# A change to a kernel

A Trainium2 kernel in raw Bass. Each change is traced through the code before it is run; then its result is given, and at the end why.

## The inputs

From the reference program:

~~~python
kernel_name = 'mk_gnn_resnorm_d1_gnn_r8_b42399'
_drawn_inputs = setup_inputs
def setup_inputs(seed: int=0):
    np.random.seed(seed)
    _w = jnp.asarray
    def _rec_inputs():
        import jax
        import jax.numpy as jnp
        _gk = jax.random.key(seed)
        x = -0.000202 + 1 * jax.random.normal(jax.random.fold_in(_gk, 1), (12500, 128), jnp.float32)
        _s = jax.random.randint(jax.random.fold_in(_gk, 2), (200000,), 0, 12500, jnp.int32)
        _d = jax.random.randint(jax.random.fold_in(_gk, 3), (200000,), 0, 12500, jnp.int32)
        _loop = jnp.arange(12500, dtype=jnp.int32)
        src = jnp.concatenate([_s, _d, _loop])
        dst = jnp.concatenate([_d, _s, _loop])
        _o = jnp.argsort(dst, stable=True)
        src = src[_o]
        dst = dst[_o]
        return (x, src, dst)
    x, src, dst = _rec_inputs()
    def _L0_gnn_setup():
        import jax, jax.numpy as jnp
        import numpy as np
        N_NODES = 6250
        N_EDGES = 100000
        IN_FEAT = 128
        OUT_FEAT = 128
        key = jax.random.key(seed)
        ks = jax.random.split(key, 9)
        s = 1.0 / np.sqrt(IN_FEAT)
        return {'x': jax.random.normal(ks[0], (N_NODES, IN_FEAT), dtype=jnp.float32), 'src': jax.random.randint(ks[1], (N_EDGES,), 0, N_NODES), 'dst': jax.random.randint(ks[2], (N_EDGES,), 0, N_NODES), 'W1': jax.random.uniform(ks[3], (IN_FEAT, OUT_FEAT), jnp.float32, -s, s), 'b1': jax.random.uniform(ks[4], (OUT_FEAT,), jnp.float32, -s, s), 'W2': jax.random.uniform(ks[5], (OUT_FEAT, 1), jnp.float32, -s, s), 'b2': jax.random.uniform(ks[6], (1,), jnp.float32, -s, s), 'W4': jax.random.uniform(ks[7], (IN_FEAT, OUT_FEAT), jnp.float32, -s, s), 'b4': jax.random.uniform(ks[8], (OUT_FEAT,), jnp.float32, -s, s)}
    _L0_gnn_all = _L0_gnn_setup()
    _L0_gnn_in = {k: v for k, v in _L0_gnn_all.items() if k in ('W1', 'b1', 'W2', 'b2', 'W4', 'b4')}
    del _L0_gnn_all
    return {'x': x, 'src': src, 'dst': dst, 'L0_gnn_W1': _L0_gnn_in['W1'], 'L0_gnn_b1': _L0_gnn_in['b1'], 'L0_gnn_W2': _L0_gnn_in['W2'], 'L0_gnn_b2': _L0_gnn_in['b2'], 'L0_gnn_W4': _L0_gnn_in['W4'], 'L0_gnn_b4': _L0_gnn_in['b4']}
def setup_inputs(seed=0):
    import zlib
    import numpy as np
    out = dict(_drawn_inputs(seed))
    spreads = {}
    factors = {'L0_gnn_b1': 26.638}
    for name, (base, spread) in spreads.items():
        noise = np.random.default_rng([zlib.crc32(name.encode()), seed]).standard_normal(out[name].shape)
        drawn = base * np.exp(spread * noise) if base else spread * noise
        out[name] = jnp.asarray(drawn.astype(out[name].dtype))
    for name, factor in factors.items():
        out[name] = (out[name] * factor).astype(out[name].dtype)
    return out
~~~

## The kernel

This version passes the check below. Parts that the changes do not touch are left out, as marked.

~~~python
import concourse.bass as bass
from concourse import mybir
from contextlib import ExitStack
FP32 = mybir.dt.float32
BF16 = mybir.dt.bfloat16
I32 = mybir.dt.int32
ALU = mybir.AluOpType
ACT = mybir.ActivationFunctionType
AX = mybir.AxisListType
P = 128
F = 128
EPS = 1e-5
ROUND = 12582912.0
BT = 7
NB = 4
K = BT * NB
CHUNK = K * P
BATCH = BT * P
NEAR = 42
WK = 3 * NEAR
SW = F + 2
RB = 6
SB = 3
SLOTS = 4
DB = 2
HELD = 21
EARLY = 3
PACE = {10: 12, 13: 18, 16: 24}
PAIRS = (BT + 1) // 2
STEPS = 4
GT = 4
COLS = 8
BANKS = 6
STAGES = 4
GU = 4
ZR = 10
class Sizes:
    def __init__(self, nodes, edges):
# ... lines 39 to 49 left out
        self.last_base = nodes - P
        self.gp = max(n for n in range(1, P) if edges % (n * GU) == 0 and nodes % (n * GU) == 0)
        self.edge_turns = edges // (self.gp * GU)
        self.node_tiles = nodes // self.gp
# ... lines 54 to 56 left out
        self.held = [(h + 1) * self.batches // (HELD + 1) for h in range(HELD)]
        assert min(b - a for a, b in zip([0] + self.held, self.held)) > PAIRS * STEPS and self.groups > 16
class Chain:
    def __init__(self, eng, sem, before):
        self.eng, self.sem, self.count = eng, sem, before
    def __call__(self, ins):
        ins.then_inc(self.sem, 1)
        self.count = self.count + 1
        self.eng.wait_ge(self.sem, self.count)
def wait(eng, sem, value):
    if value > 0:
        eng.wait_ge(sem, value)
def build(nc, x, src, dst, W1, b1, W2, b2, W4, b4, x_cols, x_turned, src_tiles, dst_tiles, firsts, out):
    z = Sizes(x.shape[0], src.shape[0])
    with ExitStack() as ctx:
        def sb(name, shape, dt=FP32):
            return ctx.enter_context(nc.sbuf_tensor(name, shape, dt))
        def ps(name, shape, dt=FP32):
            return ctx.enter_context(nc.psum_tensor(name, shape, dt))
        def sem(name):
            return ctx.enter_context(nc.semaphore(name))
        def sems(name, n):
            return [sem(f"{name}{i}") for i in range(n)]
        acc = nc.dram_tensor("acc", (z.nodes + P, F + 1), FP32, kind="Internal").ap()
        table = nc.dram_tensor("table", (z.nodes, 2 * F), FP32, kind="Internal").ap()
        parts_of = nc.dram_tensor("parts_of", (SLOTS, 3 * P, F), BF16, kind="Internal").ap()
        w14 = sb("w14", [P, 2 * F])
        w2 = sb("w2", [P, 1])
        w2_rows = sb("w2_rows", [P, F])
        b1_col = sb("b1_col", [P, 1])
        b1_rows = sb("b1_rows", [P, F])
        b2_col = sb("b2_col", [P, 1])
        b4_rows = sb("b4_rows", [P, F])
        ones_col = sb("ones_col", [P, 1])
        ident = sb("ident", [P, P])
# ... lines 92 to 95 left out
        before = sb("before", [P, P])
# ... lines 97 to 114 left out
        hot_ne = sb("hot_ne", [P, 2, BATCH], BF16)
        hot_en = sb("hot_en", [P, SB, BT, P])
        diff = sb("diff", [P, BT, F])
        logit = sb("logit", [P, 2, BT])
        scaled_x = sb("scaled_x", [P, SB, BT, SW])
        window = sb("window", [P, 3, F])
        winT = sb("winT", [P, 2, P])
        lin = sb("lin", [P, 3, F])
        own = sb("own", [P, F])
        rest = sb("rest", [P, F])
        stage = sb("stage", [P, 2, 3, F], BF16)
        carry_sel = sb("carry_sel", [P, 2, P])
        sums = sb("sums", [P, SW])
        sw1 = sb("sw1", [P, 1])
        mix = sb("mix", [P, F])
# ... lines 130 to 142 left out
        def in_arena(n):
            lo = taken[0]
            taken[0] = lo + n
            assert taken[0] <= RB * BT * 2 * F
            return arena[:, lo:lo + n]
        dst_at = in_arena(z.tiles).bitcast(I32)
        first_i = in_arena(z.batches + 1).bitcast(I32)
# ... lines 150 to 154 left out
        g_src = in_arena(1).bitcast(I32)
        g_dst = in_arena(1).bitcast(I32)
        g_xs = in_arena(F)
        g_xd = in_arena(F)
        g_theta = in_arena(F)
        g_thetaT = in_arena(P)
        g_hidden = in_arena(P)
        g_wgt = in_arena(1)
        g_dst_f = in_arena(1)
        g_same = in_arena(P)
        g_earlier = in_arena(P)
        g_dup = in_arena(1)
        g_shift = in_arena(1)
        g_to_f = in_arena(1)
        g_to = in_arena(1).bitcast(I32)
        g_terms = in_arena(F + 1)
        g_rows = in_arena(F + 1)
        g_acc = in_arena(F + 1)
        g_x = in_arena(F)
        g_xT = in_arena(P)
        g_lin = in_arena(F)
        g_mix = in_arena(F)
        ps_z = [ps(f"ps_z{n}", [P, 2 * GT, F]) for n in range(2)]
        ps_sum = ps("ps_sum", [P, 512])
        ps_win = ps("ps_win", [P, 512])
        ps_log = ps("ps_log", [P, 512])
        ps_hid = ps("ps_hid", [P, 512])
        ps_col = ps_log[:, P:2 * P]
        ps_base = ps_log[:, 2 * P:2 * P + z.chunks]
        ps_near = ps_win[:, 0:z.batches + 1]
        ps_group = [ps_z[0][:, 0:GT, :], ps_z[0][:, GT:2 * GT, :], ps_z[1][:, 0:GT, :], ps_z[1][:, GT:2 * GT, :]] + [
            bank[:, :].rearrange("p (t f) -> p t f", f=F) for bank in (ps_hid, ps_sum)]
        ps_rel = [ps_z[n][:, 0:GT, :].rearrange("p t f -> p (t f)") for n in range(2)]
        def ps_wgt(g):
            lo = (g % 2) * BT
            return ps_log[:, lo:lo + tiles_of(g)]
        const_in = sem("const_in")
        w_in = sem("w_in")
        iota_done = sem("iota_done")
        const_chain = sem("const_chain")
        const_done = sem("const_done")
        src_in = sems("src_in", EARLY + 1)
        dst_in = sem("dst_in")
        first_in = sem("first_in")
        base_chain = sem("base_chain")
        base_ready = sem("base_ready")
        rel_ready = sem("rel_ready")
        group_in = sems("group_in", COLS)
        turned = sem("turned")
        turn_copied = sem("turn_copied")
        table_out = sems("table_out", STAGES)
        window_in = sems("window_in", 3)
        win_ready = sem("win_ready")
        own_ready = sem("own_ready")
        win_read = sem("win_read")
        high_ready = sem("high_ready")
        rest_ready = sem("rest_ready")
# ... lines 212 to 233 left out
        summed = sem("summed")
        sums_out = sem("sums_out")
        carry_ready = sem("carry_ready")
        rows_chain = sem("rows_chain")
# ... lines 238 to 258 left out
        (g_theta_ready, g_thetaT_ready, g_thetaT_copied, g_hid_ready, g_relu_ready, g_logit_ready,
         g_wgt_ready, g_terms_ready, g_dst_ready, g_spread, g_same_ready, g_to_ready, g_sum_ready,
         g_rows_ready, g_xT_ready, g_xT_copied, g_lin_ready, g_y_ready, g_chain, gn_chain) = [
            sem(name) for name in (
# ... lines 263 to 265 left out
                "g_xT_copied", "g_lin_ready", "g_y_ready", "g_chain", "gn_chain")]
        last_chunk = z.chunks - 1
        all_batches = z.batches + 1
        first_tiles = RB * BT
        def chunk_of(g):
            return min(g // NB, last_chunk)
        def chunk_and_place(g):
            return chunk_of(g), g - chunk_of(g) * NB
        def end_of(c):
            return all_batches if c == last_chunk else (c + 1) * NB
        def tiles_of(g):
            return z.tail_tiles if g == z.batches else BT
        held_no = {g: h for h, g in enumerate(z.held)}
        ringed = [g for g in range(all_batches) if g not in held_no]
        place = {g: n for n, g in enumerate(ringed)}
        def slot_of(g):
            return (place[g] % RB) * BT
        def landed(g):
            return 16 * (BT * (place[g] // RB) + tiles_of(g))
        def held_step(g):
            for h, at in enumerate(z.held):
                n = g - (z.held[h - 1] + 1 if h else 0)
                if g < at:
                    return (h, n // STEPS, n % STEPS) if 0 <= n < PAIRS * STEPS else None
            return None
        def pair(q):
            return range(2 * q, min(BT, 2 * q + 2))
        def wait_for_table(eng):
            for s in range(STAGES):
                eng.wait_ge(table_out[s], 16 * len(range(s, z.groups, STAGES)))
            eng.wait_ge(x_copied, 16 * z.groups)
        def by_chunk(a, k):
            return a[:, 0:z.chunks * k].rearrange("p (c k) -> p c k", k=k)
        def by_batch(a):
            return a[:, 0:z.chunks * K].rearrange("p (c k) -> p c k", k=BT)
        def spread_over(a, n, k):
            return a[:, 0:n].rearrange("p (c a) -> p c a", a=1).to_broadcast([P, n, k])
        def place_bases(dve):
            v = nc.vector
            link = Chain(dve, base_chain, 0)
            dve.wait_ge(first_in, 16)
            n, c = z.batches, z.chunks
            link(v.tensor_scalar(base_i[:, :], by_chunk(first_i, NB)[:, :, 0], z.last_base, None, ALU.min))
            v.tensor_tensor(by_chunk(near_off, NB), by_chunk(first_i, NB), spread_over(base_i, c, NB), ALU.subtract)
            link(v.tensor_tensor(near_off[:, n:n + 1], first_i[:, n:n + 1], base_i[:, c - 1:c], ALU.subtract))
            link(v.tensor_scalar(near_off[:, :], near_off[:, :], 0.0, float(P - NEAR), ALU.max, ALU.min))
            link(v.tensor_scalar(near_row[:, :], near_off[:, :], 3.0, None, ALU.mult))
            v.tensor_copy(base_f[:, :], base_i[:, :]).then_inc(base_ready, 1)
            dve.wait_ge(base_ready, 1)
            v.tensor_tensor(by_chunk(neg_ids, NB), by_chunk(near_off, NB), spread_over(base_f, c, NB), ALU.add)
            link(v.tensor_tensor(neg_ids[:, n:n + 1], near_off[:, n:n + 1], base_f[:, c - 1:c], ALU.add))
            v.tensor_scalar(neg_ids[:, :], neg_ids[:, :], node_no[:, :], -1.0, ALU.add, ALU.mult).then_inc(base_ready, 1)
            v.tensor_copy(ps_base, base_f[:, :]).then_inc(base_ready, 1)
            v.tensor_copy(ps_near, near_off[:, :]).then_inc(base_ready, 1)
            link(v.tensor_tensor(step[:, 1:c], base_f[:, 0:c - 1], base_f[:, 1:c], ALU.subtract))
        def place_rel(dve):
            v = nc.vector
            dve.wait_ge(dst_in, 16)
            dve.wait_ge(base_ready, 4)
            lo = z.chunks * K
            v.tensor_tensor(by_chunk(rel, K), by_chunk(dst_at, K), spread_over(ps_base, z.chunks, K), ALU.subtract)
            v.tensor_tensor(rel[:, lo:z.tiles], dst_at[:, lo:z.tiles],
                            base_i[:, last_chunk:z.chunks].to_broadcast([P, z.tiles - lo]), ALU.subtract)\
                .then_inc(rel_ready, 1)
            dve.wait_ge(rel_ready, 1)
        def in_table(a, k):
            return a.rearrange("(p i) f -> p i f", i=z.each)[:, k * GT:(k + 1) * GT, :]
        def load_group(sp, k):
            s = k % COLS
            sp.dma_start(group_cols[:, s, :, :], x_turned[:, k * GT:(k + 1) * GT, :]).then_inc(group_in[s], 16)
        def copy_x(sp, k):
            each = z.nodes // z.groups
            sp.dma_start(table[k * each:(k + 1) * each, F:2 * F], x[k * each:(k + 1) * each, :]).then_inc(x_copied, 16)
        def project_group(pe, k):
            s, bank = k % COLS, ps_group[k % BANKS]
            pe.wait_ge(group_in[s], 16 * (k // COLS + 1))
            wait(pe, turn_copied, k - BANKS + 1)
            for t in range(GT):
                last = nc.tensor.matmul(bank[0:z.tp, t, :], group_cols[:, s, t, :], w14[:, 0:F],
                                        start=True, stop=True)
            last.then_inc(turned, 1)
        def copy_group(act, k):
            s = k % STAGES
            act.wait_ge(turned, k + 1)
            wait(act, table_out[s], 16 * (k // STAGES))
            act.sem_inc(act_gate, 1)
            nc.scalar.copy(group_u[0:z.tp, s, :, :], ps_group[k % BANKS][0:z.tp, :, :]).then_inc(turn_copied, 1)
            act.wait_ge(turn_copied, k + 1)
            act.dma_start(in_table(table, k)[:, :, 0:F], group_u[0:z.tp, s, :, :]).then_inc(table_out[s], 16)
        def turn_held(pe, h, q):
            pe.wait_ge(held_in, 16 * BT * HELD)
            wait(pe, held_u_copied, h * PAIRS + q)
            for t, e in enumerate(pair(q)):
                last = nc.tensor.transpose(ps_hid[:, t * P:(t + 1) * P], held_x[:, h * BT + e, :], ident[:, :])
            last.then_inc(heldT_ready, 1)
        def copy_heldT(act, h, q):
            n = len(pair(q))
            act.wait_ge(heldT_ready, h * PAIRS + q + 1)
            wait(act, held_u_ready, h * PAIRS + q)
            nc.scalar.copy(held_xT[:, 0:n, :], ps_hid[:, 0:n * P].rearrange("p (t e) -> p t e", e=P))\
                .then_inc(heldT_copied, 1)
        def project_held(pe, h, q):
            pe.wait_ge(heldT_copied, h * PAIRS + q + 1)
            for t, e in enumerate(pair(q)):
                last = nc.tensor.matmul(ps_hid[:, (2 + t) * P:(3 + t) * P], held_xT[:, t, :], w14[:, 0:F],
                                        start=True, stop=True)
            last.then_inc(held_u_ready, 1)
        def copy_held(act, h, q):
            n = len(pair(q))
            act.wait_ge(held_u_ready, h * PAIRS + q + 1)
            if h:
                act.wait_ge(z_read, z.held[h - 1] + 1)
            nc.scalar.copy(held_u[:, 2 * q:2 * q + n, :],
                           ps_hid[:, 2 * P:(2 + n) * P].rearrange("p (t f) -> p t f", f=F)).then_inc(held_u_copied, 1)
        def load_parts(sp, g):
            buf = g % (2 * NB)
            row = sp.value_load(near_row[0:1, g:g + 1], min_val=0, max_val=3 * (P - NEAR))
            sp.dma_start(parts[0:WK, buf, :], parts_of[chunk_of(g) % SLOTS, bass.ds(row, WK), :])\
                .then_inc(parts_in[buf], 16)
        def store_parts(sp, c):
            sp.wait_ge(low_ready, c + 1)
            sp.sem_inc(sp_gate, 1)
            sp.dma_start(parts_of[c % SLOTS, :, :].rearrange("(p m) f -> p m f", m=3), stage[:, c % 2, :, :])\
                .then_inc(parts_out[c % 2], 16)
            if 0 < c < last_chunk:
                wait(sp, rows_done, c - 1)
                sp.wait_ge(win_ready, c)
                sp.sem_inc(sp_gate, 1)
                load_window(sp, c + 1)
            sp.wait_ge(parts_out[c % 2], 16 * (c // 2 + 1))
            sp.sem_inc(sp_gate, 1)
            for g in range(c * NB, end_of(c)):
                load_parts(sp, g)
        def load_window(sp, c):
            base = sp.value_load(base_i[0:1, c:c + 1], min_val=0, max_val=z.last_base)
            sp.dma_start(winT[:, c % 2, :], x_cols[:, bass.ds(base, P)]).then_inc(window_in[c % 3], 16)
            sp.dma_start(window[:, c % 3, :], x[bass.ds(base, P), :]).then_inc(window_in[c % 3], 16)
        def store_result(sp, c):
            sp.wait_ge(y_ready, c + 1)
            if c:
                sp.wait_ge(y_out[(c - 1) % 2], 16 * ((c - 1) // 2 + 1))
            sp.sem_inc(sp_gate, 1)
            base = sp.value_load(base_i[0:1, c:c + 1], min_val=0, max_val=z.last_base)
            sp.dma_start(out[bass.ds(base, P), :], yout[:, c % 2, :]).then_inc(y_out[c % 2], 16)
        def load_src(sp, lo, hi, to):
            sp.dma_start(src_at[:, lo:hi], src_tiles[:, lo:hi]).then_inc(to, 16)
        def windows_sync(sp):
            for h in range(EARLY):
                load_src(sp, z.held[h] * BT, z.held[h] * BT + BT, src_in[h])
            sp.dma_start(first_i[:, :], firsts.rearrange("(a b) -> a b", a=1).to_broadcast([P, all_batches]))\
                .then_inc(first_in, 16)
            for to, what in ((w14[:, 0:F], W1), (w14[:, F:2 * F], W4)):
                sp.dma_start(to, what).then_inc(w_in, 16)
            for k in range(COLS):
                load_group(sp, k)
            for h in range(EARLY + 1):
                lo = z.held[h - 1] * BT + BT if h else 0
                load_src(sp, lo, z.held[h] * BT if h < EARLY else z.tiles, src_in[EARLY])
            for to, what in ((w2[:, :], W2),
                             (b1_rows[:, :], b1.rearrange("(a o) -> a o", a=1).to_broadcast([P, F])),
                             (b4_rows[:, :], b4.rearrange("(a o) -> a o", a=1).to_broadcast([P, F])),
                             (w2_rows[:, :], W2.rearrange("f a -> a f").to_broadcast([P, F])),
                             (b1_col[:, :], b1.rearrange("(p a) -> p a", a=1)),
# ... lines 429 to 441 left out
            store_parts(sp, 0)
            for c in range(last_chunk + 1):
                if c < last_chunk:
                    store_parts(sp, c + 1)
                if c:
                    store_result(sp, c - 1)
            store_result(sp, last_chunk)
            for q in range(2):
                sp.wait_ge(y_out[q], 16 * len(range(q, last_chunk + 1, 2)))
            sp.sem_inc(sp_gate, 1)
        def windows_gpsimd(pool):
            for h, g in enumerate(z.held):
                if h <= EARLY:
                    pool.wait_ge(src_in[h], 16 if h < EARLY else 16 * (EARLY + 1))
                    pool.sem_inc(pool_gate, 1)
                if h in PACE:
# ... lines 458 to 464 left out
            pool.sem_inc(pool_gate, 1)
            for n, g in enumerate(ringed):
                if n >= RB:
                    pool.wait_ge(scaled, ringed[n - RB] + 1)
                    pool.sem_inc(pool_gate, 1)
                if n >= 2:
                    pool.wait_ge(z_ready, ringed[n - 2] + 1)
                for t in range(tiles_of(g)):
                    ids = bass.IndirectOffsetOnAxis(ap=src_at[:, g * BT + t:g * BT + t + 1], axis=0)
                    nc.gpsimd.indirect_dma_start(gath[:, slot_of(g) + t, :], None, table, ids)\
                        .then_inc(gathered[place[g] % RB], 16)
        def windows_tensor(pe):
            def own_side(g):
                b, buf = g % 2, g % (2 * NB)
                wait(pe, relu_ready, g - 1)
                pe.wait_ge(parts_in[buf], 16 * (g // (2 * NB) + 1))
                pe.wait_ge(hot_ready, g + 1)
                for t in range(tiles_of(g)):
                    last = nc.tensor.matmul(ps_z[b][:, t, :], hot_ne[0:WK, b, t * P:(t + 1) * P],
                                            parts[0:WK, buf, :], start=True, stop=True)
                last.then_inc(z_ready, 1)
            def carry(c):
                pe.wait_ge(carry_ready, c)
                pe.wait_ge(sums_out, c)
                nc.tensor.matmul(ps_sum[:, 0:SW], carry_sel[:, c % 2, :], sums[:, :], start=True, stop=False)
            def add_up(g):
                b = g % SB
                stop = g + 1 == end_of(chunk_of(g))
                pe.wait_ge(hot_en_ready, g + 1)
                pe.wait_ge(scaled, g + 1)
                pe.wait_ge(wgt_col_ready, g + 1)
                for t in range(tiles_of(g)):
                    last = nc.tensor.matmul(ps_sum[:, 0:SW], hot_en[:, b, t, :], scaled_x[:, b, t, :],
                                            start=(g == 0 and t == 0), stop=(stop and t == tiles_of(g) - 1))
                last.then_inc(summed, 1)
            def project_window(c):
                pe.wait_ge(window_in[c % 3], 32 * (c // 3 + 1))
                wait(pe, win_read, c)
                nc.tensor.matmul(ps_win[:, 0:2 * F], winT[:, c % 2, :], w14[:, :], start=True, stop=True)\
                    .then_inc(win_ready, 1)
            pe.wait_ge(w_in, 16 * 2)
            for k in range(z.groups):
                project_group(pe, k)
                if k == z.groups // 2:
                    pe.wait_ge(judged, 1)
                    project_window(0)
            pe.wait_ge(turn_copied, z.groups)
            check_tensor(pe)
            for g in range(2):
                own_side(g)
            project_window(1)
            for g in range(all_batches):
                c, j = chunk_and_place(g)
                if g + 2 < all_batches:
                    own_side(g + 2)
                if j == 2 and c + 2 <= last_chunk:
                    project_window(c + 2)
                if j == 0 and c:
                    carry(c)
                add_up(g)
                if held_step(g):
                    h, q, step_no = held_step(g)
                    if step_no == 0:
                        turn_held(pe, h, q)
                    if step_no == 2:
                        project_held(pe, h, q)
        def windows_scalar(act):
            def load_dst_rows(p):
                lo, hi = p * DB * BATCH, min(z.edges, (p + 1) * DB * BATCH)
                nc.scalar.dma_start(dst_rows[0:WK, p % 2, 0:hi - lo],
                                    dst[lo:hi].rearrange("(a e) -> a e", a=1).to_broadcast([WK, hi - lo]))\
                    .then_inc(rows_of_dst_in[p % 2], 16)
            def distance(g):
                b, p, lo = g % 2, g // DB, g % DB * BATCH
                n = tiles_of(g) * P if g < z.batches else z.left
                wait(act, hot_ready, g - 1)
                act.wait_ge(rows_of_dst_in[p % 2], 16 * (p // 2 + 1))
                nc.scalar.activation(away[0:WK, b, 0:n], dst_rows[0:WK, p % 2, lo:lo + n], ACT.Abs,
                                     bias=neg_ids[0:WK, g:g + 1]).then_inc(away_ready, 1)
            def one_hot(g):
                b = g % 2
                n = tiles_of(g) * P if g < z.batches else z.left
                wait(act, z_ready, g - 1)
                act.wait_ge(away_ready, g + 1)
                nc.scalar.activation(hot_ne[0:WK, b, 0:n], away[0:WK, b, 0:n], ACT.Relu, bias=ones_col[0:WK, :],
                                     scale=-1.0).then_inc(hot_ready, 1)
            def gate(g):
                b, n = g % 2, tiles_of(g)
                wait(act, summed, g + 1 - SB)
                act.wait_ge(logit_ready, g + 1)
                nc.scalar.activation(ps_wgt(g), logit[:, b, 0:n], ACT.Sigmoid, bias=b2_col[:, :])\
                    .then_inc(wgt_ready, 1)
                nc.scalar.activation(scaled_x[:, g % SB, 0:n, F], logit[:, b, 0:n], ACT.Sigmoid, bias=b2_col[:, :])\
                    .then_inc(wgt_col_ready, 1)
            def high(c):
                act.wait_ge(own_ready, c + 1)
                wait(act, parts_out[c % 2], 16 * (c // 2))
                nc.scalar.copy(stage[:, c % 2, 0, :], own[:, :]).then_inc(high_ready, 1)
            def mid(c):
                act.wait_ge(rest_ready, c + 1)
                nc.scalar.copy(stage[:, c % 2, 1, :], rest[:, :]).then_inc(mid_ready, 1)
            for p in range(2):
                load_dst_rows(p)
            for k in range(z.groups):
                copy_group(act, k)
                if k == z.groups // 2 + 3:
                    high(0)
                if k == z.groups // 2 + 6:
                    mid(0)
            act.wait_ge(const_in, 16 * 6)
            act.wait_ge(base_ready, 2)
            for g in range(3):
                distance(g)
                one_hot(g)
            load_dst_rows(2)
            for g in range(all_batches):
                c, j = chunk_and_place(g)
                if j == 1 and c < last_chunk:
                    mid(c + 1)
                gate(g)
                if j == 0 and c < last_chunk:
                    high(c + 1)
                if g + 3 < all_batches:
                    distance(g + 3)
                    one_hot(g + 3)
                if g % DB == 0 and g + 3 + DB < all_batches:
                    load_dst_rows((g + 2) // DB + 2)
                if held_step(g):
                    h, q, step_no = held_step(g)
                    if step_no == 1:
                        copy_heldT(act, h, q)
                    if step_no == 3:
                        copy_held(act, h, q)
        def inverse_root(link):
            v = nc.vector
            link(v.tensor_scalar(var[:, :], mv[:, 1:2], EPS, None, ALU.add))
            v.tensor_scalar(neg_half[:, :], var[:, :], -0.5, None, ALU.mult)
            link(v.tensor_scalar(bits[:, :], var[:, :].bitcast(I32), 1, None, ALU.logical_shift_right))
            link(v.tensor_scalar(rstd[:, :].bitcast(I32), bits[:, :], -1.0, float(0x5F3759DF), ALU.mult, ALU.add))
            for _ in range(3):
                link(v.scalar_tensor_tensor(square[:, :], rstd[:, :], rstd[:, :], neg_half[:, :],
                                            ALU.mult, ALU.mult))
                link(v.scalar_tensor_tensor(rstd[:, :], square[:, :], 1.5, rstd[:, :], ALU.add, ALU.mult))
        ROWS, NORM = 4, 9
        def windows_vector(dve):
            v = nc.vector
            def difference(g):
                b, n = g % 2, tiles_of(g)
                dve.wait_ge(z_ready, g + 1)
                if g in held_no:
                    dve.wait_ge(held_u_copied, (held_no[g] + 1) * PAIRS)
                    u = held_u[:, 0:n, :]
                else:
                    dve.wait_ge(gathered[place[g] % RB], landed(g))
                    u = gath[:, slot_of(g):slot_of(g) + n, 0:F]
                v.tensor_tensor(ps_z[b][:, 0:n, :], ps_z[b][:, 0:n, :], u, ALU.subtract).then_inc(z_read, 1)
                dve.wait_ge(z_read, g + 1)
            def weigh(g):
                b, n = g % 2, tiles_of(g)
                wait(dve, logit_ready, g)
                v.scalar_tensor_tensor(diff[:, 0:n, :], ps_z[b][:, 0:n, :], 0.0,
                                       w2_rows[:, :].rearrange("p (a f) -> p a f", a=1).to_broadcast([P, n, F]),
                                       ALU.max, ALU.mult).then_inc(relu_ready, 1)
            def add_logit(g):
                b, n = g % 2, tiles_of(g)
                wait(dve, wgt_col_ready, g - 1)
                dve.wait_ge(relu_ready, g + 1)
                v.tensor_reduce(logit[:, b, 0:n], diff[:, 0:n, :], AX.X, ALU.add).then_inc(logit_ready, 1)
            def one_hot_rows(g):
                b, n, lo = g % SB, tiles_of(g), g * BT
                wait(dve, summed, g + 1 - SB)
                v.tensor_tensor(hot_en[:, b, 0:n, :],
                                ps_col.rearrange("p (a n) -> p a n", a=1).to_broadcast([P, n, P]),
                                rel[:, lo:lo + n].rearrange("p (t a) -> p t a", a=1).to_broadcast([P, n, P]),
                                ALU.is_equal).then_inc(hot_en_ready, 1)
            def scale_rows(g):
                b, n = g % 2, tiles_of(g)
                rows = held_x[:, held_no[g] * BT:held_no[g] * BT + n, :] if g in held_no else \
                    gath[:, slot_of(g):slot_of(g) + n, F:2 * F]
                dve.wait_ge(wgt_ready, g + 1)
                v.tensor_tensor(scaled_x[:, g % SB, 0:n, 0:F], rows,
                                ps_wgt(g).rearrange("p (t a) -> p t a", a=1).to_broadcast([P, n, F]), ALU.mult)\
                    .then_inc(scaled, 1)
            def take_sums(c):
                dve.wait_ge(summed, end_of(c))
                v.tensor_copy(sums[:, :], ps_sum[:, 0:SW]).then_inc(sums_out, 1)
            def take_window(c):
                dve.wait_ge(win_ready, c + 1)
                wait(dve, low_ready, c)
                v.tensor_tensor(own[:, :], ps_win[:, 0:F], b1_rows[:, :], ALU.add).then_inc(own_ready, 1)
                wait(dve, rows_done, c - 2)
                v.tensor_tensor(lin[:, c % 3, :], ps_win[:, F:2 * F], b4_rows[:, :], ALU.add).then_inc(win_read, 1)
            def take_high(c):
                dve.wait_ge(high_ready, c + 1)
                v.tensor_tensor(rest[:, :], own[:, :], stage[:, c % 2, 0, :], ALU.subtract).then_inc(rest_ready, 1)
            def low(c):
                dve.wait_ge(mid_ready, c + 1)
                v.tensor_tensor(stage[:, c % 2, 2, :], rest[:, :], stage[:, c % 2, 1, :], ALU.subtract)\
                    .then_inc(low_ready, 1)
            def select_carry(c):
                v.tensor_scalar(carry_sel[:, c % 2, :], col_minus_row[:, :], step[:, c:c + 1], None,
                                ALU.is_equal).then_inc(carry_ready, 1)
            def finish_rows(c):
                link = Chain(dve, rows_chain, c * ROWS)
                dve.wait_ge(sums_out, c + 1)
                dve.wait_ge(win_read, c + 1)
                link(v.tensor_scalar(sw1[:, :], sums[:, F:F + 1], 1.0, None, ALU.add))
                link(v.scalar_tensor_tensor(mix[:, :], window[:, c % 3, :], sw1[:, :],
                                            sums[:, 0:F], ALU.mult, ALU.subtract))
                v.scalar_tensor_tensor(y[:, :], lin[:, c % 3, :], sums[:, F + 1:F + 2],
                                       mix[:, :], ALU.mult, ALU.add).then_inc(rows_done, 1)
                dve.wait_ge(rows_done, c + 1)
                link(v.bn_stats(stats[:, :], y[:, :]))
                dve.sem_inc(dve_gate, 1)
                link(v.bn_aggr(mv[:, :], stats[:, :]))
            def normalise(c):
                link = Chain(dve, norm_chain, c * NORM)
                inverse_root(link)
                dve.sem_inc(dve_gate, 1)
                wait(dve, y_out[c % 2], 16 * (c // 2))
                v.scalar_tensor_tensor(yout[:, c % 2, :], y[:, :], mv[:, 0:1], rstd[:, :].to_broadcast([P, F]),
                                       ALU.subtract, ALU.mult).then_inc(y_ready, 1)
            def judge(piece):
                lo, full, n = z.chunks * K, z.full_tiles, z.last_rows
                behind = dst_at.bitcast(FP32)
                link = Chain(dve, judge_chain, JUDGE[piece])
                if piece == 0:
                    link(v.memset(extremes[:, :], 0.0))
                    v.tensor_reduce(extremes[:, 0:1], rel[:, 0:full], AX.X, ALU.max)
                    v.tensor_reduce(extremes[:, 1:2], rel[:, 0:full], AX.X, ALU.min)
                    link(v.tensor_copy(extremes[0:n, 2:3], rel[0:n, full:z.tiles]))
                if piece == 1:
                    v.tensor_tensor(by_batch(behind), by_batch(rel), spread_over(ps_near, z.batches, BT), ALU.subtract)
                    link(v.tensor_tensor(behind[:, lo:z.tiles], rel[:, lo:z.tiles],
                                         near_off[:, z.batches:z.batches + 1].to_broadcast([P, z.tiles - lo]),
                                         ALU.subtract))
                if piece == 2:
                    v.tensor_reduce(extremes[:, 3:4], behind[:, 0:full], AX.X, ALU.max)
                    v.tensor_reduce(extremes[:, 4:5], behind[:, 0:full], AX.X, ALU.min)
                    v.tensor_copy(extremes[0:n, 5:6], behind[0:n, full:z.tiles])
                    v.tensor_reduce(extremes[:, 6:7], step[:, 1:z.chunks], AX.X, ALU.max)
                    link(v.tensor_reduce(extremes[:, 7:8], step[:, 1:z.chunks], AX.X, ALU.min))
                if piece == 3:
                    for w, (e, most) in enumerate(((0, P - 1.0), (2, P - 1.0), (3, NEAR - 1.0), (5, NEAR - 1.0), (6, 0.0))):
                        v.tensor_scalar(wrong[:, w:w + 1], extremes[:, e:e + 1], most, None, ALU.is_gt)
                    for w, (e, least) in enumerate(((1, 0.0), (2, 0.0), (4, 0.0), (5, 0.0), (7, -float(P)))):
                        v.tensor_scalar(wrong[:, 5 + w:6 + w], extremes[:, e:e + 1], least, None, ALU.is_lt)
                    v.tensor_scalar(wrong[:, 10:11], base_f[:, 0:1], 0.0, None, ALU.not_equal)
                    link(v.tensor_scalar(wrong[:, 11:12], base_f[:, last_chunk:z.chunks], float(z.last_base), None,
                                         ALU.not_equal))
                    v.tensor_reduce(bad[:, :], wrong[:, :], AX.X, ALU.add).then_inc(judged, 1)
            place_bases(dve)
            place_rel(dve)
            select_carry(1)
            for piece in range(len(JUDGE)):
                judge(piece)
            dve.wait_ge(const_in, 16 * 6)
            take_window(0)
            take_high(0)
            low(0)
            check_vector(dve)
            for g in range(all_batches):
                c, j = chunk_and_place(g)
                difference(g)
                weigh(g)
                if j == 1 and c < last_chunk:
                    low(c + 1)
                one_hot_rows(g)
                add_logit(g)
                if j == 0 and c < last_chunk:
                    take_window(c + 1)
                if j == 1 and c:
                    take_sums(c - 1)
                scale_rows(g)
                if j == 0 and c < last_chunk:
                    take_high(c + 1)
                if j == 1 and c:
                    finish_rows(c - 1)
                if j == 2 and c:
                    normalise(c - 1)
                if j == 3 and c + 2 <= last_chunk:
                    select_carry(c + 2)
            take_sums(last_chunk)
            finish_rows(last_chunk)
            normalise(last_chunk)
        JUDGE = (0, 2, 3, 4)
        def constants_gpsimd(pool):
            nc.gpsimd.iota(col_minus_row[:, :], [[1, P]], base=0, channel_multiplier=-1,
                           allow_small_or_imprecise_dtypes=True).then_inc(iota_done, 1)
            nc.gpsimd.iota(row_no[:, :], [[0, 1]], base=0, channel_multiplier=1,
                           allow_small_or_imprecise_dtypes=True).then_inc(iota_done, 1)
        def constants_vector(dve):
            v = nc.vector
            dve.wait_ge(iota_done, 2)
            link = Chain(dve, const_chain, 0)
            v.tensor_scalar(ident[:, :], col_minus_row[:, :], 0.0, None, ALU.is_equal)
            v.tensor_scalar(before[:, :], col_minus_row[:, :], 0.0, None, ALU.is_lt)
            v.tensor_scalar(ps_col, col_minus_row[:, :], row_no[:, :], None, ALU.add)
            link(v.tensor_scalar(part_no[:, :], row_no[:, :], 1.0, 1.0 / 3.0, ALU.subtract, ALU.mult))
            link(v.tensor_scalar(node_no[:, :], part_no[:, :], ROUND, None, ALU.add))
            link(v.tensor_scalar(node_no[:, :], node_no[:, :], ROUND, None, ALU.subtract))
            v.memset(ones_col[:, :], 1.0)
            v.memset(scaled_x[:, :, :, F + 1:SW], 1.0)
            v.memset(hot_ne[:, :, :], 0.0)
            v.tensor_scalar(spare_row[:, :], row_no[:, :], float(z.nodes), None, ALU.add).then_inc(const_done, 1)
            dve.wait_ge(const_done, 1)
        def check_tensor(pe):
            pe.wait_ge(judged, 1)
            nc.tensor.matmul(ps_log[0:1, 0:1], bad[:, :], ones_col[:, :], start=True, stop=True)\
                .then_inc(total_ready, 1)
        def check_vector(dve):
            link = Chain(dve, flag_chain, 0)
            dve.wait_ge(total_ready, 1)
            link(nc.vector.tensor_scalar(flag_f[0:1, :], ps_log[0:1, 0:1], 1.0, None, ALU.min))
            nc.vector.tensor_copy(flag[0:1, :], flag_f[0:1, :]).then_inc(flag_ready, 1)
        G, tiles = z.gp, z.edge_turns * GU
        def edge_tiles(eng, tile):
            with eng.Fori(0, z.edge_turns) as i:
                for u in range(GU):
                    tile(i * GU + u, i, u)
        def node_tiles(eng, tile):
            with eng.Fori(0, z.node_tiles // GU) as i:
                for u in range(GU):
                    tile(i * GU + u, i, u)
# ... lines 789 to 799 left out
            def edge(t, i, u):
                sp.wait_ge(g_tile, t + 1)
                sp.dma_start(g_src[0:G, :], src[bass.ds(t * G, G)].rearrange("(p a) -> p a", a=1))\
                    .then_inc(g_ids_in[u], 16)
                sp.dma_start(g_dst[0:G, :], dst[bass.ds(t * G, G)].rearrange("(p a) -> p a", a=1))\
                    .then_inc(g_ids_in[u], 16)
            def node(n, i, u):
                sp.dma_start(g_acc[0:G, :], acc[bass.ds(n * G, G), :]).then_inc(g_node_in[u], 16)
                sp.dma_start(g_x[0:G, :], x[bass.ds(n * G, G), :]).then_inc(g_node_in[u], 16)
                sp.wait_ge(g_y_ready, n + 1)
                sp.dma_start(out[bass.ds(n * G, G), :], yout[0:G, 0, :]).then_inc(g_node_out[u], 16)
                sp.wait_ge(g_node_out[u], 16 * (i + 1))
                sp.sem_inc(sp_gate, 1)
# ... lines 813 to 815 left out
        def general_gpsimd(pool):
            def edge(t, i, u):
# ... lines 818 to 825 left out
                nc.gpsimd.indirect_dma_start(acc, bass.IndirectOffsetOnAxis(ap=g_to[0:G, :], axis=0),
                                             g_rows[0:G, :], None, compute_op=ALU.add)\
                    .then_inc(g_added[u], 16)
                pool.wait_ge(g_added[u], 16 * (i + 1))
                pool.sem_inc(g_tile, 1)
            edge_tiles(pool, edge)
        def general_tensor(pe):
            def edge(t, i, u):
                pe.wait_ge(g_theta_ready, t + 1)
                nc.tensor.transpose(ps_rel[1][:, 0:G], g_theta[0:G, :], ident[0:G, 0:G])\
                    .then_inc(g_thetaT_ready, 1)
                pe.wait_ge(g_dst_ready, t + 1)
                nc.tensor.matmul(ps_rel[0][0:G, 0:G], g_dst_f[0:G, :].to_broadcast([G, G]), ident[0:G, 0:G],
                                 start=True, stop=True).then_inc(g_spread, 1)
                pe.wait_ge(g_thetaT_copied, t + 1)
                nc.tensor.matmul(ps_hid[:, 0:G], w14[:, 0:F], g_thetaT[:, 0:G], start=True, stop=True)\
                    .then_inc(g_hid_ready, 1)
                pe.wait_ge(g_relu_ready, t + 1)
                nc.tensor.matmul(ps_log[0:G, 0:1], g_hidden[:, 0:G], w2[:, :], start=True, stop=True)\
                    .then_inc(g_logit_ready, 1)
                pe.wait_ge(g_same_ready, t + 1)
                pe.wait_ge(g_terms_ready, t + 1)
                nc.tensor.matmul(ps_sum[0:G, 0:F + 1], g_same[0:G, 0:G], g_terms[0:G, :],
                                 start=True, stop=True).then_inc(g_sum_ready, 1)
            def node(n, i, u):
                pe.wait_ge(g_node_in[u], 32 * (i + 1))
                nc.tensor.transpose(ps_rel[1][:, 0:G], g_x[0:G, :], ident[0:G, 0:G]).then_inc(g_xT_ready, 1)
                pe.wait_ge(g_xT_copied, n + 1)
                nc.tensor.matmul(ps_win[0:G, 0:F], g_xT[:, 0:G], w14[:, F:2 * F], start=True, stop=True)\
                    .then_inc(g_lin_ready, 1)
            edge_tiles(pe, edge)
            node_tiles(pe, node)
        def general_scalar(act):
            def edge(t, i, u):
                act.wait_ge(g_thetaT_ready, t + 1)
                nc.scalar.copy(g_thetaT[:, 0:G], ps_rel[1][:, 0:G]).then_inc(g_thetaT_copied, 1)
                act.wait_ge(g_hid_ready, t + 1)
                nc.scalar.activation(g_hidden[:, 0:G], ps_hid[:, 0:G], ACT.Relu, bias=b1_col[:, :])\
                    .then_inc(g_relu_ready, 1)
                act.wait_ge(g_logit_ready, t + 1)
                nc.scalar.activation(g_wgt[0:G, :], ps_log[0:G, 0:1], ACT.Sigmoid, bias=b2_col[0:G, :])\
                    .then_inc(g_wgt_ready, 1)
            def node(n, i, u):
                act.wait_ge(g_xT_ready, n + 1)
                nc.scalar.copy(g_xT[:, 0:G], ps_rel[1][:, 0:G]).then_inc(g_xT_copied, 1)
            edge_tiles(act, edge)
            node_tiles(act, node)
        def general_vector(dve):
            EDGE, NODE = 4, 14
# ... lines 875 to 878 left out
            def edge(t, i, u):
# ... lines 880 to 900 left out
                dve.wait_ge(g_sum_ready, t + 1)
                v.tensor_copy(g_rows[0:G, :], ps_sum[0:G, 0:F + 1]).then_inc(g_rows_ready, 1)
            def node(n, i, u):
                link = Chain(dve, gn_chain, n * NODE)
# ... lines 905 to 918 left out
        def unless_placed(eng, general):
            eng.wait_ge(flag_ready, 1)
            asked = eng.value_load(flag[0:1, :], min_val=0, max_val=1)
            with eng.If(asked > 0):
                general(eng)
        block = ctx.enter_context(nc.Block())
        @block.sync
        def _(sp):
            windows_sync(sp)
            unless_placed(sp, general_sync)
        @block.gpsimd
        def _(pool):
            constants_gpsimd(pool)
            windows_gpsimd(pool)
            unless_placed(pool, general_gpsimd)
        @block.tensor
        def _(pe):
            pe.wait_ge(const_done, 1)
            windows_tensor(pe)
            unless_placed(pe, general_tensor)
        @block.scalar
        def _(act):
            act.wait_ge(const_done, 1)
            windows_scalar(act)
            unless_placed(act, general_scalar)
        @block.vector
        def _(dve):
            constants_vector(dve)
            windows_vector(dve)
            unless_placed(dve, general_vector)
_INS = ["x", "src", "dst", "L0_gnn_W1", "L0_gnn_b1", "L0_gnn_W2", "L0_gnn_b2", "L0_gnn_W4", "L0_gnn_b4"]
# ... lines 950 to 962 left out
def kernel(**inputs):
    import concourse.bacc as _bacc
    from concourse import mybir as _mybir
    from concourse.bass_utils import run_bass_kernel_spmd as _run
    nc = _bacc.Bacc("TRN2", target_bir_lowering=False, num_devices=1)
    arrays = lay_out(inputs)
    args = [nc.dram_tensor(name, a.shape, _mybir.dt.from_np(a.dtype), kind="ExternalInput").ap()
            for name, a in arrays.items()]
    out = nc.dram_tensor("out", arrays["in_x"].shape, _mybir.dt.float32, kind="ExternalOutput").ap()
    build(nc, *args, out)
    r = _run(nc, [arrays], core_ids=[0])
    return r.results[0]["out"]
~~~

## The check

Each version is built for the chip and then run in the instruction-level simulator with its race detector on. The run must end, and the outputs must be finite and agree with the reference within bounds. A version can fail by a data race, a semaphore race, a deadlock, NaN or inf, wrong values, a read of memory that it has not written, or a refusal by the build. The simulator fills memory that was never written with NaN and refuses most reads of bytes that still belong to an earlier tile.

## Change 1, to the kernel above

~~~diff
--- before.py
+++ after.py
@@ -182,6 +182,12 @@
         ps_col = ps_log[:, P:2 * P]
         ps_base = ps_log[:, 2 * P:2 * P + z.chunks]
         ps_near = ps_win[:, 0:z.batches + 1]
+        turns = [ps_sum, ps_win]
+        def ps_sums(c):
+            return turns[c % 2][:, 0:SW]
+        def ps_window(c):
+            bank = ps_win if c == 1 else turns[(c + 1) % 2]
+            return bank[:, 2 * F:4 * F]
         ps_group = [ps_z[0][:, 0:GT, :], ps_z[0][:, GT:2 * GT, :], ps_z[1][:, 0:GT, :], ps_z[1][:, GT:2 * GT, :]] + [
             bank[:, :].rearrange("p (t f) -> p t f", f=F) for bank in (ps_hid, ps_sum)]
         ps_rel = [ps_z[n][:, 0:GT, :].rearrange("p t f -> p (t f)") for n in range(2)]
@@ -486,21 +492,23 @@
             def carry(c):
                 pe.wait_ge(carry_ready, c)
                 pe.wait_ge(sums_out, c)
-                nc.tensor.matmul(ps_sum[:, 0:SW], carry_sel[:, c % 2, :], sums[:, :], start=True, stop=False)
+                nc.tensor.matmul(ps_sums(c), carry_sel[:, c % 2, :], sums[:, :], start=False, stop=False)
             def add_up(g):
                 b = g % SB
-                stop = g + 1 == end_of(chunk_of(g))
+                c, j = chunk_and_place(g)
+                stop = g + 1 == end_of(c)
                 pe.wait_ge(hot_en_ready, g + 1)
                 pe.wait_ge(scaled, g + 1)
                 pe.wait_ge(wgt_col_ready, g + 1)
                 for t in range(tiles_of(g)):
-                    last = nc.tensor.matmul(ps_sum[:, 0:SW], hot_en[:, b, t, :], scaled_x[:, b, t, :],
-                                            start=(g == 0 and t == 0), stop=(stop and t == tiles_of(g) - 1))
+                    last = nc.tensor.matmul(ps_sums(c), hot_en[:, b, t, :], scaled_x[:, b, t, :],
+                                            start=(j == 0 and t == 0), stop=(stop and t == tiles_of(g) - 1))
                 last.then_inc(summed, 1)
             def project_window(c):
                 pe.wait_ge(window_in[c % 3], 32 * (c // 3 + 1))
                 wait(pe, win_read, c)
-                nc.tensor.matmul(ps_win[:, 0:2 * F], winT[:, c % 2, :], w14[:, :], start=True, stop=True)\
+                wait(pe, sums_out, c - 2)
+                nc.tensor.matmul(ps_window(c), winT[:, c % 2, :], w14[:, :], start=True, stop=True)\
                     .then_inc(win_ready, 1)
             pe.wait_ge(w_in, 16 * 2)
             for k in range(z.groups):
@@ -519,9 +527,9 @@
                     own_side(g + 2)
                 if j == 2 and c + 2 <= last_chunk:
                     project_window(c + 2)
-                if j == 0 and c:
+                add_up(g)
+                if j == 1 and c:
                     carry(c)
-                add_up(g)
                 if held_step(g):
                     h, q, step_no = held_step(g)
                     if step_no == 0:
@@ -582,8 +590,10 @@
                 if j == 1 and c < last_chunk:
                     mid(c + 1)
                 gate(g)
-                if j == 0 and c < last_chunk:
-                    high(c + 1)
+                if g == 0:
+                    high(1)
+                if j == 3 and c + 2 <= last_chunk:
+                    high(c + 2)
                 if g + 3 < all_batches:
                     distance(g + 3)
                     one_hot(g + 3)
@@ -647,13 +657,13 @@
                     .then_inc(scaled, 1)
             def take_sums(c):
                 dve.wait_ge(summed, end_of(c))
-                v.tensor_copy(sums[:, :], ps_sum[:, 0:SW]).then_inc(sums_out, 1)
+                v.tensor_copy(sums[:, :], ps_sums(c)).then_inc(sums_out, 1)
             def take_window(c):
                 dve.wait_ge(win_ready, c + 1)
                 wait(dve, low_ready, c)
-                v.tensor_tensor(own[:, :], ps_win[:, 0:F], b1_rows[:, :], ALU.add).then_inc(own_ready, 1)
+                v.tensor_tensor(own[:, :], ps_window(c)[:, 0:F], b1_rows[:, :], ALU.add).then_inc(own_ready, 1)
                 wait(dve, rows_done, c - 2)
-                v.tensor_tensor(lin[:, c % 3, :], ps_win[:, F:2 * F], b4_rows[:, :], ALU.add).then_inc(win_read, 1)
+                v.tensor_tensor(lin[:, c % 3, :], ps_window(c)[:, F:2 * F], b4_rows[:, :], ALU.add).then_inc(win_read, 1)
             def take_high(c):
                 dve.wait_ge(high_ready, c + 1)
                 v.tensor_tensor(rest[:, :], own[:, :], stage[:, c % 2, 0, :], ALU.subtract).then_inc(rest_ready, 1)
@@ -715,7 +725,6 @@
                     v.tensor_reduce(bad[:, :], wrong[:, :], AX.X, ALU.add).then_inc(judged, 1)
             place_bases(dve)
             place_rel(dve)
-            select_carry(1)
             for piece in range(len(JUDGE)):
                 judge(piece)
             dve.wait_ge(const_in, 16 * 6)
@@ -731,8 +740,10 @@
                     low(c + 1)
                 one_hot_rows(g)
                 add_logit(g)
-                if j == 0 and c < last_chunk:
-                    take_window(c + 1)
+                if g == 0:
+                    take_window(1)
+                if j == 3 and c + 2 <= last_chunk:
+                    take_window(c + 2)
                 if j == 1 and c:
                     take_sums(c - 1)
                 scale_rows(g)
@@ -742,8 +753,8 @@
                     finish_rows(c - 1)
                 if j == 2 and c:
                     normalise(c - 1)
-                if j == 3 and c + 2 <= last_chunk:
-                    select_carry(c + 2)
+                if j == 2 and c < last_chunk:
+                    select_carry(c + 1)
             take_sums(last_chunk)
             finish_rows(last_chunk)
             normalise(last_chunk)
~~~

### Trace

1. Hunks in order.
- New `turns = [ps_sum, ps_win]`, `ps_sums(c)` (columns 0:130 of bank `c % 2`) and `ps_window(c)` (columns 256:512 of bank `(c+1) % 2`, with c = 1 forced to `ps_win`).
- `carry`: target `ps_sums(c)`, `start=False`.
- `add_up`: target `ps_sums(c)`, start at `j == 0 and t == 0`.
- `project_window`: extra wait `sums_out >= c-2`, new target.
- PE loop: `carry(c)` moves behind `add_up` at j == 1.
- ACT: `high(1)` at g = 0, `high(c+2)` at j == 3.
- DVE: `take_sums` and `take_window` read the new places; `take_window(1)` runs at g = 0, `take_window(c+2)` at j == 3; `select_carry(c+1)` at j == 2, with the early `select_carry(1)` removed.

2. Shapes. SW = 130 and 4F = 512, so both regions fit one 2 KiB bank and do not overlap. Edges 412500 give 3223 tiles, about 460 batches plus a tail and 115 chunks; the exact lines are in the partly hidden `__init__`. The last chunk then has j = 0..4, so j == 1 always precedes its stopping matmul.

3. Bank map. Sums: chunk 0 `ps_sum`, 1 `ps_win`, 2 `ps_sum`. Windows: 0, 1 and 2 in `ps_win`, 3 in `ps_sum`, 4 in `ps_win`. So `ps_window(c+2)` shares a bank with `ps_sums(c+1)` and `ps_sums(c-1)`, not with `ps_sums(c)`.

4. Does a window projection clear bits of an open sum? As the Trainium skill's PSUM page states, a starting matmul clears the written bits of the whole bank in its quadrants. `project_window(c+2)` is issued at j == 2 of chunk c into bank (c+1)%2, while chunk c accumulates in bank c%2. At g = 6 (c = 1) it writes `ps_sum` while the sum is in `ps_win`. At g = 2 it writes `ps_win` while the sum is in `ps_sum`. No open group is hit.

5. Does the projection overwrite or collide with sums still to be read? For window 3 the bank held sums 0, read by `take_sums(0)` at g = 5. `wait(pe, sums_out, c - 2)` is `sums_out >= 1`, exactly that copy. In the middle, window 50 needs `sums_out >= 48`, which is `take_sums(47)`, last user of that bank. The window 2 wait is for 0 and `ps_win` has held no sums yet. `wait(pe, win_read, c)` covers the earlier window readers.

6. Does the next chunk's sum collide with DVE reading the window? `take_window(2)` runs on DVE at g = 3 and reads `ps_win`; `add_up(4)` starts in `ps_win`. That matmul follows `pe.wait_ge(scaled, g + 1)`, here 5, and `scale_rows(4)` is later on the strict FIFO DVE queue. DVE also waits in between for its own `z_read` at g = 4. The read has finished. Windows 0 and 1: `project_window(1)` waits `win_read >= 1`, and `take_window(1)` at g = 0 precedes anything further in `ps_win`, since `project_window(2)` waits `win_read >= 2`.

7. Early contents. `ps_near` spans `ps_win` columns 0:461 and is used only in `judge` piece 1; `project_window(0)` comes after `pe.wait_ge(judged, 1)`. Bank `ps_sum` also serves `ps_group`, but PE waits `turn_copied >= z.groups` before the main loop. Closed by those waits.

8. Carry arithmetic. At g = 4 the first matmul starts and sets bits on columns 0:130; `add_up(5)` adds; then `carry(1)` with `start=False` adds `carry_sel` times sums 0. Every column it names has its bit set. `pe.wait_ge(sums_out, c)` is 1, raised at DVE g = 5 before `scale_rows(5)`, so no cycle arises with `add_up(5)`. `take_sums(1)` waits `summed >= 8`, after the carry, because matmuls complete in program order. The total is the same, in another order.

9. `sums` reuse: `take_sums(c)` overwrites what `carry(c)` read; `summed >= end_of(c)` covers it. `carry_sel`: `select_carry(1)` runs at g = 2 and gives count 1 for `carry(1)` at g = 5. At chunk c, `select_carry(c+1)` rewrites the slot read by `carry(c-1)`; DVE already passed `summed >= end_of(c-1)` at j == 1. `step` is written in `place_bases` under a chain wait. The last select is at c = last-1, and the last carry is for last_chunk. Counts match.

10. `own`, `lin`, `stage` reuse. `take_window(c+2)` waits `low_ready >= c+2`, raised by `low(c+1)` at j == 1, after ACT's `high` and DVE's `take_high` of c+1. `lin[(c+2)%3]` was last read by `finish_rows(c-1)`, and the wait is `rows_done >= c`, which is that one, at j == 1. `high(c+2)` fills the `stage` half of chunk c and waits for its store on `parts_out`; that store was released by `low(c)` one chunk earlier. `take_high(c+2)` follows at j == 0 of chunk c+1, `mid` and `low` at j == 1, in the same count order.

11. Can the earlier `take_window` deadlock? At DVE j == 3 it needs `win_ready >= c+3`, from PE j == 2. PE needs window c+2 loaded: `store_parts(c+1)` waits `low_ready >= c+2`, `rows_done >= c` and `win_ready >= c+1`, all from DVE at j <= 1 or PE a chunk earlier. SP's preceding `store_result(c-2)` needs `normalise(c-2)`, done in chunk c-1. PE `own_side(g+2)` needs `weigh(g)` at j == 2 and the parts loaded by the same `store_parts`. All lie before DVE j == 3. ACT at j == 3 issues `gate(g)` first, whose `logit_ready` comes from `add_logit` before `take_window`; then `high` waits on `own_ready`. DVE's `scale_rows` only needs `gate`. No cycle.
At g = 0: window 1 is projected before the loop (its initial load is in left-out `windows_sync` lines), then `add_logit(0)`, `take_window(1)`, `gate(0)`, `high(1)`, `take_high(1)` go through.

12. Ends. Windows stop at `c + 2 <= last_chunk` on PE, ACT and DVE alike: 115 each, counting 0 and 1. `load_window` is still guarded by `win_ready >= c+1` for `winT` and `rows_done` for `window`. DVE operands each read one PSUM tensor, which is legal.

13. Weighing: the riskiest access is `project_window(c)` into the bank that held sums c-3; `wait(pe, sums_out, c - 2)` closes it, and the following accumulation is held off by `scaled`. No fault was found; the forecast is a pass.

Verdict before the run: it passes the check (chance of passing: 90 in 100).

### Result

The version passed the check. It also gave the right result on a Trainium2 chip.

## Why change 1 passed

A near version failed with a data race:

~~~text
PsumBankConflict: PSUM bank conflict (core 0): DVE READ(ps_sum) and the earlier PE WRITE(ps_sum) both use PSUM bank 4, partitions 0-31, and nothing orders them: the earlier instruction is PE instruction #192 and engine DVE is only synchronized with PE instructions through #178.
Prior Instruction I-23661 :  PE Matmult out=[dt.float32@ps_sum_set+256:[[512, 128], [1, 130]]] in=[dt.float32@scaled_x_set+1690:[[2730, 128], [1, 130]], dt.float32@hot_en_set+1664:[[2688, 128], [1, 128]]] start_tensor_calc=False stop_tensor_calc=False tile_size=(128, 128) tile_position=(0, 0)  update:S[summed]++1
[cut]
~~~

From that version to this one (the hunks that bear on the fault; 3 others are left out):

~~~diff
--- before.py
+++ after.py
@@ -177,5 +177,4 @@
         ps_z = [ps(f"ps_z{n}", [P, 2 * GT, F]) for n in range(2)]
         ps_sum = ps("ps_sum", [P, 512])
-        ps_sums = [ps_sum[:, n * 256:n * 256 + SW] for n in range(2)]
         ps_win = ps("ps_win", [P, 512])
         ps_log = ps("ps_log", [P, 512])
@@ -184,4 +183,10 @@
         ps_base = ps_log[:, 2 * P:2 * P + z.chunks]
         ps_near = ps_win[:, 0:z.batches + 1]
+        turns = [ps_sum, ps_win]
+        def ps_sums(c):
+            return turns[c % 2][:, 0:SW]
+        def ps_window(c):
+            bank = ps_win if c == 1 else turns[(c + 1) % 2]
+            return bank[:, 2 * F:4 * F]
         ps_group = [ps_z[0][:, 0:GT, :], ps_z[0][:, GT:2 * GT, :], ps_z[1][:, 0:GT, :], ps_z[1][:, GT:2 * GT, :]] + [
             bank[:, :].rearrange("p (t f) -> p t f", f=F) for bank in (ps_hid, ps_sum)]
@@ -497,5 +502,5 @@
                 pe.wait_ge(wgt_col_ready, g + 1)
                 for t in range(tiles_of(g)):
-                    last = nc.tensor.matmul(ps_sums[c % 2], hot_en[:, b, t, :], scaled_x[:, b, t, :],
+                    last = nc.tensor.matmul(ps_sums(c), hot_en[:, b, t, :], scaled_x[:, b, t, :],
                                             start=(j == 0 and t == 0), stop=(stop and t == tiles_of(g) - 1))
                 last.then_inc(summed, 1)
@@ -503,5 +508,6 @@
                 pe.wait_ge(window_in[c % 3], 32 * (c // 3 + 1))
                 wait(pe, win_read, c)
-                nc.tensor.matmul(ps_win[:, 0:2 * F], winT[:, c % 2, :], w14[:, :], start=True, stop=True)\
+                wait(pe, sums_out, c - 2)
+                nc.tensor.matmul(ps_window(c), winT[:, c % 2, :], w14[:, :], start=True, stop=True)\
                     .then_inc(win_ready, 1)
             pe.wait_ge(w_in, 16 * 2)
@@ -650,11 +658,11 @@
             def take_sums(c):
                 dve.wait_ge(summed, end_of(c))
-                v.tensor_copy(sums[:, :], ps_sums[c % 2]).then_inc(sums_out, 1)
+                v.tensor_copy(sums[:, :], ps_sums(c)).then_inc(sums_out, 1)
             def take_window(c):
                 dve.wait_ge(win_ready, c + 1)
                 wait(dve, low_ready, c)
-                v.tensor_tensor(own[:, :], ps_win[:, 0:F], b1_rows[:, :], ALU.add).then_inc(own_ready, 1)
+                v.tensor_tensor(own[:, :], ps_window(c)[:, 0:F], b1_rows[:, :], ALU.add).then_inc(own_ready, 1)
                 wait(dve, rows_done, c - 2)
-                v.tensor_tensor(lin[:, c % 3, :], ps_win[:, F:2 * F], b4_rows[:, :], ALU.add).then_inc(win_read, 1)
+                v.tensor_tensor(lin[:, c % 3, :], ps_window(c)[:, F:2 * F], b4_rows[:, :], ALU.add).then_inc(win_read, 1)
             def take_high(c):
                 dve.wait_ge(high_ready, c + 1)
@@ -733,6 +741,8 @@
                 one_hot_rows(g)
                 add_logit(g)
-                if j == 0 and c < last_chunk:
-                    take_window(c + 1)
+                if g == 0:
+                    take_window(1)
+                if j == 3 and c + 2 <= last_chunk:
+                    take_window(c + 2)
                 if j == 1 and c:
                     take_sums(c - 1)
~~~

The easiest break is `take_sums(c - 1)` at j == 1 of chunk c. `add_up` no longer waits for `sums_out` through a preceding `carry`, so PE may already be adding chunk c while DVE copies chunk c-1.

The near version kept both sums in halves of one bank, `ps_sum[:, n * 256:n * 256 + SW]`. The message's PE write is at `ps_sum_set+256` with `hot_en_set+1664`, which is buffer 1, tile 6. Batch 4 has 4 % 3 = 1, so it fits the last matmul of `add_up(4)`. The DVE read is likely `take_sums(0)`, which waits only for `summed` of 4. The columns are disjoint but the bank is shared.

The passing version has `return turns[c % 2][:, 0:SW]`: batch 4 writes `ps_win` while DVE reads `ps_sum`. The windows had to move too, and `wait(pe, sums_out, c - 2)` holds window 3 off `ps_sum` until sums 0 are copied. `take_window(c + 2)` at j == 3 reads before `scaled` releases the next chunk's sums into that bank.

The rule, that two engines must be ordered by bank and quadrant rather than by address, stands in the message and in the Trainium skill's PSUM page. The kernel before the change was protected by `pe.wait_ge(sums_out, c)` in `carry`, issued before the chunk's first `add_up`.

The trace in hindsight. The forecast was right. Steps 3 to 6 carried it with the bank map, the `sums_out` wait and the `scaled` wait. The pair in the near version's message, the next chunk's `add_up` against `take_sums`, was never tested by name; only the map of step 3 covers it.

Step 7 is false in "used only in `judge` piece 1": `place_bases` also writes `ps_near`. Step 11 is false in "PE a chunk earlier": `win_ready >= c+1` comes from window c, projected at j == 2 of chunk c-2, or before the loop for windows 0 and 1. Neither alters the outcome.

Steps 2 and 11 leaned on left-out lines for the sizes and first window loads. The pass settles the doubt about deadlock at g = 0 for these inputs.

To carry over. When a change lets PE accumulate the next PSUM sum before DVE has copied the last one, check that the two sums lie in different banks, not merely different columns. Then check every other tensor moved into those banks for a wait on the last reader.
